# A change to a kernel

A Trainium2 kernel in raw Bass. Each change is traced through the code before it is run; then its result is given, and at the end why.

## The inputs

From the reference program:

~~~python
kernel_name = 'mk_sandwich_d2_jaxref_r8_4b14be'
~~~

The reference program's inputs, by name, type and shape:

~~~text
L0_attn_seq: float32 [2, 2048, 128]
L0_attn_norm_w: float32 [128]
L0_attn_w_qkv: float32 [128, 3072]
L0_attn_pm_k: float32 [16, 16, 64]
L0_attn_pm_v: float32 [16, 16, 64]
L0_attn_w_out: float32 [1024, 128]
L0_attn_b_out: float32 [128]
L0_ffn_g1: float32 [128]
L0_ffn_g2: float32 [128]
L0_ffn_Wq: float32 [128, 128]
L0_ffn_Wkc: float32 [32, 128]
L0_ffn_Wvc: float32 [32, 128]
L0_ffn_Wo: float32 [128, 128]
L0_ffn_Wr: float32 [8, 128]
L0_ffn_expert_bias: float32 [8]
L0_ffn_sW1: float32 [128, 128]
L0_ffn_sW2: float32 [128, 128]
L0_ffn_sW3: float32 [128, 128]
L0_ffn_eW1: float32 [8, 128, 128]
L0_ffn_eW2: float32 [8, 128, 128]
L0_ffn_eW3: float32 [8, 128, 128]
L1_attn_Wq: float32 [2, 128, 128]
L1_attn_Wk: float32 [128, 128]
L1_attn_Wv: float32 [128, 128]
L1_attn_Wo: float32 [128, 256]
L1_ffn_router_W: float32 [128, 8]
L1_ffn_router_b: float32 [8]
L1_ffn_ln_g: float32 [8, 128]
L1_ffn_ln_b: float32 [8, 128]
L1_ffn_W1: float32 [8, 128, 512]
L1_ffn_b1: float32 [8, 512]
L1_ffn_W2: float32 [8, 512, 128]
L1_ffn_b2: float32 [8, 128]
~~~

## The kernel

This version passes the check below. Parts that the changes do not touch are left out, as marked.

~~~python
import numpy as np
import concourse.bass as bass
import concourse.mybir as mybir
from contextlib import ExitStack
F32 = mybir.dt.float32
F32R = mybir.dt.float32r
BF16 = mybir.dt.bfloat16
U32 = mybir.dt.uint32
ALU = mybir.AluOpType
ACT = mybir.ActivationFunctionType
AXX = mybir.AxisListType.X
P = 128
D = 128
BATCH = 2
SEQ = 2048
TILES = BATCH * SEQ // P
BT = SEQ // P
BLK = 512
BPT = BLK // P
# ... lines 20 to 32 left out
    def sb(self, name, shape, dt=F32):
        return self.ctx.enter_context(self.nc.sbuf_tensor(self.prefix + name, shape, dt))
# ... lines 35 to 37 left out
    def sem(self, name):
        s = self.nc.alloc_semaphore(self.prefix + name)
        self.sems.append(s)
        return s
# ... lines 42 to 44 left out
def matmul_split(nc, out, lhs_hi, lhs_lo, rhs_hi, rhs_lo, start=True, stop=True):
    nc.tensor.matmul(out, lhs_hi, rhs_hi, start=start, stop=False)
    nc.tensor.matmul(out, lhs_lo, rhs_hi, start=False, stop=False)
    return nc.tensor.matmul(out, lhs_hi, rhs_lo, start=False, stop=stop)
# ... lines 49 to 67 left out
def local_attention(nc, dr, X, g):
    m = Mem(nc, "a_")
    with m:
# ... lines 71 to 81 left out
        with Mem(nc, "a0_") as t:
# ... lines 83 to 90 left out
            CT = TILES // CH
# ... lines 92 to 106 left out
            with nc.Block() as block:
# ... lines 108 to 123 left out
                def _(dve):
                    nc.vector.memset(eps[:, :], -0.5).then_inc(stat, 1)
                    def chunk(c):
                        at = 1 + c * CS
                        tiles = slice(c * CT, (c + 1) * CT)
# ... lines 129 to 154 left out
                def _(pool):
                    def power(c):
                        tiles = slice(c * CT, (c + 1) * CT)
# ... lines 158 to 196 left out
        pt = m.sb("pt", [P, H0 + 2, P])
# ... lines 198 to 206 left out
        zeroed = m.sem("zeroed")
# ... lines 208 to 219 left out
        exp_done = m.sem("exp_done")
# ... lines 221 to 261 left out
        with nc.Block() as block:
# ... lines 263 to 274 left out
            def _(dve):
# ... lines 276 to 302 left out
                def softmax_back(a, s):
                    T = a * ST + s
# ... lines 305 to 314 left out
                def out_read(a, s):
                    T = a * ST + s
# ... lines 317 to 325 left out
                def finish(a, s):
                    T = a * ST + s
# ... lines 328 to 371 left out
            def _(pool):
                def add(b, *gs):
# ... lines 374 to 418 left out
            def _(act):
                def high(b):
                    act.wait_ge(xt_mm, b + 1)
                    nc.scalar.activation(xth[:, :], turned_bank(b), ACT.Copy).then_inc(xth_ready, 1)
                def exps(a, s, j):
                    act.wait_ge(s_max, (a * ST + s) * QUADS + j + 1)
                    for k in range(8):
                        slot = 8 * j + k
                        nc.scalar.activation(e[:, s, slot, :], sbank[:, 2 * j + k // 4, k % 4 * KEYS0:(k % 4 + 1) * KEYS0],
                                             ACT.Exp, bias=mx[:, s, slot:slot + 1]).then_inc(exp_done, 1)
                def evacuate(a, s, *fills):
                    for i in fills:
                        F = (a * ST + s) * FILLS + i
                        kind, q = FILL[i]
                        act.wait_ge(fill_mm, F + 1)
                        nh = 2 if (kind, q) == ("pt", 4) else 4
                        to = pt if kind == "pt" else ot
                        nc.scalar.activation(to[:, 4 * q:4 * q + nh, :],
                                             filled_bank(a, s, i)[:, 0:nh * P].rearrange("p (a b) -> p a b", b=P),
                                             ACT.Copy).then_inc(fill_copied, 1)
                def values(b, c):
                    act.wait_ge(v_mm, b * 2 * ST + c + 1)
                    nc.scalar.activation(v[:, b % 3, c // 2, (c % 2) * 512:(c % 2) * 512 + 512], pbank[:, c % 2, :],
                                         ACT.Copy).then_inc(v_copied, 1)
# ... lines 443 to 471 left out
            def _(pe):
                ident, identb = g["ident"], g["identb"]
# ... lines 474 to 501 left out
                def scores(b, s, j):
                    T = b * ST + s
                    if T > 0:
                        pe.wait_ge(exp_done, (T - 1) * H0 + 8 * j + 8)
# ... lines 506 to 512 left out
                    for i in range(4):
                        for hf in range(2):
                            q0 = s * P + 64 * hf
                            for rg in range(2):
                                rows, half = slice(64 * rg, 64 * rg + 64), slice(64 * hf, 64 * hf + 64)
                                last = nc.tensor.matmul(sbank[half, 2 * j + rg, i * KEYS0:(i + 1) * KEYS0],
                                                        qt[rows, par(b), 4 * j + i, q0:q0 + 64],
                                                        kt[rows, par(b), 4 * j + i, 2 * s + hf, :],
                                                        start=False, stop=True, skip_group_check=True)
                    last.then_inc(s_mm, 1)
                def fill(a, s, *fills):
                    T = a * ST + s
                    for i in fills:
# ... lines 526 to 531 left out
                        if kind == "pt":
                            for k in range(4 if q < 4 else 2):
                                part = pb[:, s, 4 * q + k, :] if q < 4 else ppm[:, s, k * P:(k + 1) * P]
                                last = nc.tensor.transpose(bank[:, k * P:(k + 1) * P], part, ident[:, :])
                        else:
                            pe.wait_ge(fill_copied, T * FILLS + FILL.index(("pt", 2 * q + 1)) + 1)
                            if (s, q) == (0, 0):
                                pe.wait_ge(v_copied, (a + 1) * 2 * ST)
                            for pr in range(4 * q, 4 * q + 4):
                                for hh in range(2):
                                    h = 2 * pr + hh
                                    last = nc.tensor.matmul(
                                        bank[64 * hh:64 * hh + 64, (pr % 4) * P:(pr % 4 + 1) * P],
                                        v[:, a % 3, s, h * DH0:(h + 1) * DH0], pt[:, slot_of(h), :], start=True, stop=True)
                        last.then_inc(fill_mm, 1)
                def out_project(a, s):
                    T = a * ST + s
# ... lines 549 to 554 left out
                    for i in range(2):
                        last = nc.tensor.matmul(bank[:, 0:D], pt[:, H0 + i, :], pmvw[:, i, :], start=False, stop=(i == 1))
# ... lines 557 to 609 left out
class Stats:
    CHUNKS = 4
    CT = TILES // CHUNKS
# ... lines 613 to 624 left out
def stats_vector(nc, dve, X, S, eps2, mid=None):
    nc.vector.memset(S.half[:, :], -0.5).then_inc(S.step, 1)
    for c in range(S.CHUNKS):
        at = 1 + c * S.chunk_steps
        tiles = slice(c * S.CT, (c + 1) * S.CT)
        for i in range(tiles.start, tiles.stop):
            nc.vector.bn_stats(S.bst[:, i, :], X[:, i, :]).then_inc(S.step, 1)
        for i in range(tiles.start, tiles.stop):
            dve.wait_ge(S.step, at + i - tiles.start + 1)
            nc.vector.bn_aggr(S.mean[:, i, :], S.bst[:, i, :]).then_inc(S.step, 1)
        dve.wait_ge(S.step, at + 2 * S.CT)
        nc.vector.tensor_scalar(S.vt[:, tiles], S.mean[:, tiles, 1], 1e-5, eps2, ALU.add, ALU.mult).then_inc(S.step, 1)
        nc.vector.tensor_scalar(S.ve[:, 0, tiles], S.mean[:, tiles, 1], 1e-5, None, ALU.add).then_inc(S.step, 1)
        dve.wait_ge(S.step, at + 2 * S.CT + 2)
        nc.vector.tensor_tensor(S.ve[:, 1, tiles], S.vt[:, tiles], S.mean[:, tiles, 1], ALU.add).then_inc(S.step, 1)
    if mid:
        mid()
def stats_pool(nc, pool, S, rows=slice(0, 2)):
    n = rows.stop - rows.start
    for c in range(S.CHUNKS):
        tiles = slice(c * S.CT, (c + 1) * S.CT)
        pool.wait_ge(S.step, 1 + (c + 1) * S.chunk_steps)
        nc.gpsimd.tensor_tensor(S.rs[:, rows, tiles], S.ve[:, rows, tiles],
                                S.half[:, 0:n * S.CT].rearrange("p (a b) -> p a b", b=S.CT),
                                ALU.pow).then_inc(S.powed, 1)
HB = 4
DK = D // HB
QROWS = 3 * DK
SCALE_B = 1.0 / np.sqrt(np.float32(DK))
KT = SEQ // P
NCH = SEQ // BLK
# ... lines 656 to 662 stand in the diff
    with m:
        xn = m.sb("xn", [P, 2, BPT, D])
# ... lines 665 to 679 stand in the diff
        misc = m.ps("misc")
        r_done = m.sem("r_done")
        zeroed = m.sem("zeroed")
        xn_ready = m.sem("xn_ready")
        xt_mm = m.sem("xt_mm")
# ... lines 685 to 692 left out
        q_mm = m.sem("q_mm")
        q_hi = m.sem("q_hi")
        q_lo = m.sem("q_lo")
        p1_mm = m.sem("p1_mm")
        p1_max = m.sem("p1_max")
        m_neg = m.sem("m_neg")
        m_split = m.sem("m_split")
# ... lines 700 to 710 stand in the diff
        PAIRS_OF_TILES = KT // 2
        def pass_bank(r):
            return misc[:, :] if r % 3 == 2 else p1b[:, r % 3, :]
        def q_bank(hh):
# ... lines 715 to 725 stand in the diff
            return 3 if 1 <= g <= 5 else 2 if g == 6 else 0
        with nc.Block() as block:
# ... lines 728 to 737 stand in the diff
                        dve.wait_ge(xt_mm, n - 1)
                    for s in range(BPT):
                        tile = n * BPT + s
                        nc.vector.tensor_scalar(xn[:, i % 2, s, :], X[:, tile, :], S.mean[:, tile, 0:1],
                                                S.rr[:, tile:tile + 1], ALU.subtract, ALU.mult).then_inc(xn_ready, 1)
                def x_low(b, i):
                    dve.wait_ge(xh_ready, b * BB + i + 1)
                    cols = slice(i * BLK, (i + 1) * BLK)
                    nc.vector.tensor_tensor(xl[:, cols], stb[:, i, :], xh[:, cols].bitcast(F32),
                                            ALU.subtract).then_inc(xl_ready, 1)
                def kv_read(b, i):
                    n = b * BB + i
                    cols = slice(i * BLK, (i + 1) * BLK)
                    dve.wait_ge(kv_mm, n + 1)
                    if i >= 2:
                        dve.wait_ge(vt_mm, n - 1)
                    nc.vector.tensor_copy(vt[QROWS:P, i % 2, :], p1b[QROWS:P, i % 2, :]).then_inc(vt_ready, 1)
                    dve.wait_ge(k_hi, n + 1)
                    nc.vector.tensor_tensor(ks[DK:2 * DK, cols], p1b[DK:2 * DK, i % 2, :],
# ... lines 757 to 763 stand in the diff
                    norm(b, 1)
                    x_low(b, 0)
                    for i in range(BB):
                        if i + 2 < BB:
                            norm(b, i + 2)
                        if i + 1 < BB:
                            x_low(b, i + 1)
                        kv_read(b, i)
                        if i > 0:
# ... lines 773 to 783 stand in the diff
                        nc.vector.tensor_reduce(mxp[:, r // NCH, r % NCH:r % NCH + 1], pass_bank(r), AXX,
                                                ALU.max).then_inc(p1_max, 1)
                    dve.wait_ge(p1_max, V * P1 + P1)
                    nc.vector.tensor_reduce(negm[:, :, :].rearrange("p h t -> p (h t)"), mxp[:, :, :], AXX, ALU.max,
# ... lines 788 to 829 stand in the diff
                def x_high(b, i):
                    act.wait_ge(xt_mm, b * BB + i + 1)
                    nc.scalar.activation(xh[:, i * BLK:(i + 1) * BLK], stb[:, i, :], ACT.Copy).then_inc(xh_ready, 1)
                def load(b):
                    x_high(b, 0)
                    x_high(b, 1)
                    for i in range(BB):
                        if i + 2 < BB:
                            x_high(b, i + 2)
                        n = b * BB + i
                        act.wait_ge(kv_mm, n + 1)
                        act.wait_ge(vt_ready, n + 1)
# ... lines 842 to 872 stand in the diff
                            max_row(U + 1)
                    evacuate(U)
            @block.gpsimd
# ... lines 876 to 885 stand in the diff
                        last = nc.tensor.transpose(stb[:, i, s * P:(s + 1) * P], xn[:, i % 2, s, :], ident[:, :])
                    last.then_inc(xt_mm, 1)
                def turn_values(b, i):
                    n = b * BB + i
                    if i >= 2:
                        pe.wait_ge(v_ready, n - 1)
                    pe.wait_ge(vt_ready, n + 1)
                    for s in range(BPT):
                        last = nc.tensor.transpose(vbank(i)[:, s * DK:(s + 1) * DK], vt[QROWS:P, i % 2, s * P:(s + 1) * P],
                                                   ident[QROWS:P, QROWS:P])
                    last.then_inc(vt_mm, 1)
                def load(b):
                    turn_in(b, 0)
                    turn_in(b, 1)
                    for i in range(BB):
                        n = b * BB + i
                        cols = slice(i * BLK, (i + 1) * BLK)
# ... lines 903 to 908 left out
                        matmul_split(nc, p1b[:, i % 2, :], wkv[0][:, :], wkv[1][:, :], xh[:, cols],
                                     xl[:, cols]).then_inc(kv_mm, 1)
                        if i > 0:
                            turn_values(b, i - 1)
                    turn_values(b, BB - 1)
                    pe.wait_ge(k_lo, (b + 1) * BB)
# ... lines 915 to 966 stand in the diff
                    project(b * UNITS)
                    for r in range(P1):
                        first_pass(b * UNITS, r)
                    max_rows(b * UNITS)
                    for U, before, after in units_of(b):
# ... lines 972 to 979 stand in the diff
                                project(U + 1)
                            if gi == 1 and before:
                                post(U - 1)
                            for _ in range(passes_of(0, gi) if after else 0):
                                first_pass(U + 1, done)
                                done += 1
# ... lines 986 to 1000 stand in the diff
        w1, w2, wr, wo, ebias = w["w13"], w["w2"], w["wr"], w["wo"], w["ebias"]
        x2 = m.sb("x2", [P, TILES, D])
        nh = m.sb("nh", [P, TILES * P], F32R)
        nl = m.sb("nl", [P, TILES * P], F32R)
        lg = m.sb("lg", [P, TILES, NE])
        gate = m.sb("gate", [P, TILES, NE])
        with Mem(nc, "b2a_") as t:
# ... lines 1008 to 1036 left out
            with nc.Block() as block:
                @block.scalar
                def _(act):
                    with act.Fori(0, NBLK // GRP) as gi:
                        n = gi * GRP
                        for i in group:
                            nc.scalar.activation(aos[:, i, :, :], ao[:, bass.ds((n + i) * BPT, BPT), :],
                                                 ACT.Copy).then_inc(copied, 1)
                        for i in group:
                            act.wait_ge(at_mm, n + i + 1)
                            nc.scalar.activation(aot[:, i, :], bk[:, 2 * i, :], ACT.Copy).then_inc(at_ready, 1)
                        for i in group:
                            act.wait_ge(xt_mm, n + i + 1)
                            nc.scalar.activation(nh[:, bass.ds((n + i) * BLK, BLK)], bk[:, 2 * i, :],
                                                 ACT.Copy).then_inc(xh_done, 1)
                        for i in group:
                            act.wait_ge(l_mm, n + i + 1)
                            nc.scalar.activation(lt[:, i, :], bk[0:32, 2 * i + 1, :], ACT.Copy).then_inc(l_copied, 1)
                @block.gpsimd
                def _(pool):
                    with pool.Fori(0, NBLK // GRP) as gi:
                        pool.wait_ge(var_done, gi * GRP + GRP)
# ... lines 1059 to 1062 left out
                def _(dve):
                    with dve.Fori(0, NBLK // GRP) as gi:
                        n = gi * GRP
                        for i in group:
                            for s in range(BPT):
                                tile = bass.ds((n + i) * BPT + s, 1)
                                nc.vector.tensor_scalar(h[:, i, s, :], X[:, tile, :], S.mean[:, tile, 0], S.r[:, tile],
                                                        ALU.subtract, ALU.mult).then_inc(ln, 1)
                        for i in group:
# ... lines 1072 to 1074 left out
                            nc.vector.tensor_tensor(x2[:, blk, :], bk[:, 2 * i + 1, :].rearrange("p (a b) -> p a b", b=D),
                                                    h[:, i, :, :], ALU.add).then_inc(x2_done, 1)
                        for i in group:
                            blk = bass.ds((n + i) * BPT, BPT)
                            dve.wait_ge(x2_done, n + i + 1)
                            nc.vector.tensor_tensor(sq[:, i, :, :], x2[:, blk, :], x2[:, blk, :], ALU.mult)\
                                .then_inc(sq_done, 1)
                        for i in group:
                            dve.wait_ge(sq_done, n + i + 1)
                            nc.vector.tensor_reduce(ss[:, i, :], sq[:, i, :, :], AXX, ALU.add).then_inc(sum_done, 1)
                        for i in group:
                            dve.wait_ge(sum_done, n + i + 1)
                            nc.vector.tensor_scalar(sv[:, i, :], ss[:, i, :], 1.0 / D, 1e-6, ALU.mult,
                                                    ALU.add).then_inc(var_done, 1)
                        dve.wait_ge(powed, gi + 1)
                        for i in group:
                            nc.vector.tensor_tensor(xn[:, i, :, :], x2[:, bass.ds((n + i) * BPT, BPT), :],
                                                    r2[:, i, :, None].to_broadcast([P, BPT, D]),
                                                    ALU.mult).then_inc(xn_done, 1)
                        for i in group:
                            cols = bass.ds((n + i) * BLK, BLK)
                            dve.wait_ge(xh_done, n + i + 1)
                            nc.vector.tensor_tensor(nl[:, cols], bk[:, 2 * i, :], nh[:, cols].bitcast(F32),
                                                    ALU.subtract).then_inc(xl_done, 1)
                        for i in group:
                            dve.wait_ge(lt_mm, n + i + 1)
                            nc.vector.tensor_tensor(lg[:, bass.ds((n + i) * BPT, BPT), :],
                                                    bk[:, 2 * i, 0:BPT * 32].rearrange("p (a b) -> p a b", b=32)[:, :, 0:NE],
                                                    ebias[:, None, :].to_broadcast([P, BPT, NE]), ALU.add).then_inc(l_done, 1)
                @block.tensor
                def _(pe):
                    ident = g["ident"]
                    with pe.Fori(0, NBLK // GRP) as gi:
                        n = gi * GRP
                        for i in group:
                            pe.wait_ge(copied, n + i + 1)
                            for s in range(BPT):
                                last = nc.tensor.transpose(bk[:, 2 * i, s * P:(s + 1) * P], aos[:, i, s, :], ident[:, :])
# ... lines 1113 to 1119 left out
                        for i in group:
                            pe.wait_ge(xn_done, n + i + 1)
                            for s in range(BPT):
                                last = nc.tensor.transpose(bk[:, 2 * i, s * P:(s + 1) * P], xn[:, i, s, :], ident[:, :])
                            last.then_inc(xt_mm, 1)
                        for i in group:
                            cols = bass.ds((n + i) * BLK, BLK)
                            pe.wait_ge(xh_done, n + i + 1)
                            pe.wait_ge(xl_done, n + i + 1)
                            matmul_split(nc, bk[:, 2 * i + 1, :], wr[0][:, :], wr[1][:, :], nh[:, cols],
                                         nl[:, cols]).then_inc(l_mm, 1)
                        for i in group:
                            wait_alone(pe, l_copied, n + i + 1, g["passed_pe"])
                            for s in range(BPT):
                                last = nc.tensor.transpose(bk[:, 2 * i, s * 32:(s + 1) * 32], lt[:, i, s * P:(s + 1) * P],
                                                           ident[0:32, 0:32])
# ... lines 1136 to 1139 left out
        hh = m.sb("hh", [P, 2, BLK])
# ... lines 1141 to 1151 left out
        with nc.Block() as block:
# ... lines 1153 to 1166 left out
            def _(dve):
                router.vector(nc, dve)
                with dve.Fori(0, NBLK) as n:
                    def accumulate(i):
                        e = order[i]
                        dve.wait_ge(down_mm, n * NX + i + 1)
                        for s in range(BPT):
                            tile = bass.ds(n * BPT + s, 1)
                            src = db[:, i % 2, s * P:(s + 1) * P]
                            if i == 0:
                                nc.vector.tensor_tensor(acc[:, s, None, :], db[:, 0, None, s * P:(s + 1) * P],
                                                        x2[:, tile, :], ALU.add).then_inc(acc_done, 1)
                            else:
                                dve.wait_ge(acc_done, (n * NX + i) * BPT)
                                nc.vector.scalar_tensor_tensor(acc[:, s, :], src, gate[:, tile, e], acc[:, s, :],
                                                               ALU.mult, ALU.add).then_inc(acc_done, 1)
                    for i in range(NX):
# ... lines 1184 to 1187 left out
                        nc.vector.tensor_tensor(hh[:, i % 2, :], s1[:, i % 2, :], ub[:, 2 * (i % 2) + 1, :],
                                                ALU.mult).then_inc(h_done, 1)
# ... lines 1190 to 1195 left out
            def _(pe):
                with pe.Fori(0, NBLK) as n:
                    cols = bass.ds(n * BLK, BLK)
                    def up(i):
# ... lines 1200 to 1202 left out
                        for k in range(2):
                            matmul_split(nc, ub[:, 2 * (i % 2) + k, :], w1[0][:, k, e, :], w1[1][:, k, e, :],
                                         nh[:, cols], nl[:, cols]).then_inc(up_mm, 1)
# ... lines 1206 to 1219 left out
class FinishNorm:
# ... lines 1221 to 1231 left out
    def vector(self, nc, dve, n, acc, X, S):
# ... lines 1233 to 1239 left out
        nc.vector.tensor_scalar(self.ve[:, :], self.mv[:, :, 1], 1e-5, None, ALU.add).then_inc(self.step, 1)
# ... lines 1241 to 1269 left out
class Router:
    def __init__(self, m, g, lg, gate, softmax_first):
        T = TILES
# ... lines 1273 to 1293 left out
        T, step, exps, iota = TILES, self.step, self.exps, self.g["iota"]
# ... lines 1295 to 1325 left out
        for k, dst in ((0, gate), (1, oh)):
# ... lines 1327 to 1333 left out
def ffn_layer0(nc, dr, X, g):
    with Mem(nc, "b_") as m:
        ao = m.sb("ao", [P, TILES, D])
        wq = [m.sb(f"wq{k}", [P, HB, QROWS], F32R) for k in range(2)]
# ... lines 1338 to 1341 left out
        with Mem(nc, "b0_") as t:
            S = Stats(m, t, g)
# ... lines 1344 to 1350 left out
            hi = t.sem("hi")
            lo = t.sem("lo")
# ... lines 1353 to 1389 left out
def causal_attention(nc, dr, X, g):
    with Mem(nc, "c_") as m:
# ... lines 1392 to 1398 left out
        with Mem(nc, "c0_") as t:
            S = Stats(m, t, g)
# ... lines 1401 to 1404 left out
            hi = t.sem("hi")
            lo = t.sem("lo")
            with nc.Block() as block:
# ... lines 1408 to 1415 left out
                def _(dve):
                    def weights():
                        dve.wait_ge(w_in, 16)
                        for k in range(0, NW, 2):
                            src = raw[:, k, :].rearrange("p (n two) -> p n two", two=2)
                            dst = raw[:, k + 1, :].rearrange("p (n two) -> p n two", two=2)
# ... lines 1422 to 1436 left out
        xh = m.sb("xh", [P, 2, BLK], F32R)
        xl = m.sb("xl", [P, 2, BLK], F32R)
# ... lines 1439 to 1444 left out
        pt = m.sb("pt", [P, 2, BLK])
# ... lines 1446 to 1458 left out
        misc = m.ps("misc")
# ... lines 1460 to 1473 left out
        exp_done = m.sem("exp_done")
        pt_mm = m.sem("pt_mm")
        pt_copied = m.sem("pt_copied")
        pv_mm = m.sem("pv_mm")
# ... lines 1478 to 1489 left out
        R = 1 + HC
# ... lines 1491 to 1499 left out
        with nc.Block() as block:
            @block.vector
            def _(dve):
# ... lines 1503 to 1520 left out
                def rope_low(b, q):
                    dve.wait_ge(rope_hi, b * NR + q + 1)
                    cols = slice(q // R * BLK, (q // R + 1) * BLK)
# ... lines 1524 to 1581 left out
                with dve.Fori(0, BATCH) as b:
# ... lines 1583 to 1586 left out
                    for u in range(NU):
                        for c, ahead, complete in steps_of(u):
                            if c < chunks[u]:
# ... lines 1590 to 1594 left out
                                gi = (first[u] + c) % 2
# ... lines 1596 to 1661 left out
            def _(pe):
                ident, identb = g["ident"], g["identb"]
# ... lines 1664 to 1692 left out
                def scores(b, u, c):
# ... lines 1694 to 1697 left out
                    qs = slice(qt * P, (qt + 1) * P)
                    wd = max(2, tiles_of(u, c)) * P
                    ks = slice(c * BLK, c * BLK + wd)
# ... lines 1701 to 1703 left out
                    if diag:
                        d0 = (tiles_of(u, c) - 1) * P
                        last = nc.tensor.matmul(sb4[:, k % 4, d0:d0 + P], identb[:, :], mask[:, :], start=False, stop=True,
                                                skip_group_check=True)
# ... lines 1708 to 1717 left out
                def values(b, u, c):
                    k = first[u] + c
                    pe.wait_ge(pt_copied, b * NC + k + 1)
                    if c == 0 and u > 0:
                        pe.wait_ge(o_ready, b * NU + u)
                    nt = tiles_of(u, c)
                    for a in range(nt):
                        last = nc.tensor.matmul(pv[:, 0:D], pt[:, k % 2, a * P:(a + 1) * P], v[:, c * BPT + a, :],
                                                start=(c == 0 and a == 0), stop=(c == chunks[u] - 1 and a == nt - 1))
                    last.then_inc(pv_mm, 1)
# ... lines 1728 to 1764 left out
def ffn_layer1(nc, dr, X, g, out):
    with Mem(nc, "d_") as m:
# ... lines 1767 to 1774 left out
        S = Stats(m, m, g)
# ... lines 1776 to 1797 left out
        hi = m.sem("hi")
        lo = m.sem("lo")
# ... lines 1800 to 1811 left out
        summed = m.sem("summed")
# ... lines 1813 to 1821 left out
        with nc.Block() as block:
# ... lines 1823 to 1863 left out
            def _(dve):
# ... lines 1865 to 1873 left out
                def low(n):
                    for i in group:
                        cols = slice((n + i) * BLK, (n + i + 1) * BLK)
# ... lines 1877 to 1924 left out
                with dve.Fori(0, NBLK) as n:
                    tiles = [bass.ds(n * BPT + s, 1) for s in range(BPT)]
# ... lines 1927 to 1948 left out
            def _(pe):
                ident = g["ident"]
                for n in firsts:
# ... lines 1952 to 1967 left out
                    for i in group:
                        cols = slice((n + i) * BLK, (n + i + 1) * BLK)
# ... lines 1970 to 1982 left out
                with pe.Fori(0, NBLK) as n:
                    cols = bass.ds(n * BLK, BLK)
# ... lines 1985 to 2017 left out
def host_layout(a):
# ... lines 2019 to 2043 left out
    wq, wkc, wvc = a["L0_ffn_Wq"].T, a["L0_ffn_Wkc"].T, a["L0_ffn_Wvc"].T
# ... lines 2045 to 2072 left out
        g = {"ident": gm.sb("ident", [P, P]), "identb": gm.sb("identb", [P, P], BF16), "iota": gm.sb("iota", [P, NE]),
             "passed_dve": gm.sem("passed_dve"), "passed_pe": gm.sem("passed_pe")}
# ... lines 2075 to 2089 left out
~~~

## The check

Each version is built for the chip and then run in the instruction-level simulator with its race detector on. The run must end, and the outputs must be finite and agree with the reference within bounds. A version can fail by a data race, a semaphore race, a deadlock, NaN or inf, wrong values, a read of memory that it has not written, or a refusal by the build. The simulator fills memory that was never written with NaN and refuses most reads of bytes that still belong to an earlier tile.

## Change 1, to the kernel above

~~~diff
--- before.py
+++ after.py
@@ -656,7 +656,11 @@
 NE = 8
 UNITS = 2 * BB
 P1 = 2 * BPT * NCH
-RING = 4
+RING = 6
+UQ = 256
+UT = UQ // P
+SUMS = 3
+PAIR_SUMS = KT // 2 - 1
 GRP = 4
 def mqa_attention(nc, dr, X, g, S, wq, wkv, ao):
     m = Mem(nc, "b1_")
@@ -665,15 +669,17 @@
         xh = m.sb("xh", [P, SEQ], F32R)
         xl = m.sb("xl", [P, SEQ], F32R)
         ks = m.sb("ks", [QROWS + 2, SEQ], F32R)
-        qs = [m.sb(f"qs{w}", [QROWS + 2, 2, BLK], F32R) for w in range(2)]
+        qs = [m.sb(f"qs{w}", [QROWS + 2, HB, UQ], F32R) for w in range(2)]
         vt = m.sb("vt", [P, 2, BLK])
-        v1 = m.sb("v1", [P, KT, DK + 1])
-        pt = m.sb("pt", [P, RING, 2, BLK])
-        mxp = m.sb("mxp", [P, 2 * BPT, NCH])
-        negm = m.sb("negm", [P, 2, BPT])
-        mt = m.sb("mt", [P, BPT, 2 * DK])
-        ots = m.sb("ots", [P, BLK])
-        rd = m.sb("rd", [P, BPT, 2])
+        v1 = m.sb("v1", [P, KT, DK])
+        ones = m.sb("ones", [P, DK])
+        pt = m.sb("pt", [P, RING, HB, UQ])
+        psum = m.sb("psum", [P, SUMS, HB, UQ])
+        mxp = m.sb("mxp", [P, HB * UT, NCH])
+        negm = m.sb("negm", [P, HB, UT])
+        mt = m.sb("mt", [P, UT, HB * DK])
+        ots = m.sb("ots", [P, 2, UQ])
+        rd = m.sb("rd", [P, UT, HB])
         p1b = m.ps("p1b", 2)
         stb = m.ps("stb", 4)
         pvb = m.ps("pvb")
@@ -700,11 +706,13 @@
         mt_mm = m.sem("mt_mm")
         m_row0 = m.sem("m_row0")
         m_row1 = m.sem("m_row1")
+        summed = m.sem("summed")
+        den_mm = m.sem("den_mm")
         st_mm = m.sem("st_mm")
         exp_done = m.sem("exp_done")
         pv_mm = m.sem("pv_mm")
-        pv_evac0 = m.sem("pv_evac0")
-        pv_evac1 = m.sem("pv_evac1")
+        den_last = m.sem("den_last")
+        pv_evac = m.sem("pv_evac")
         post_mm = m.sem("post_mm")
         rd_done = m.sem("rd_done")
         post_done = m.sem("post_done")
@@ -715,11 +723,13 @@
             return p1b[:, hh, :]
         def vbank(i):
             return misc if i % 2 == 0 else pvb
+        def sums_with(T):
+            return T // KT * PAIR_SUMS + min(T % KT // 2 + 1, PAIR_SUMS)
         def units_of(b):
             for u in range(UNITS):
                 yield b * UNITS + u, u > 0, u + 1 < UNITS
         def block_of(U):
-            return U % UNITS // 2
+            return U % UNITS
         def passes_of(half, g):
             if half == 0:
                 return 3 if 2 <= g <= 6 else 0
@@ -728,10 +738,9 @@
             @block.vector
             def _(dve):
                 nc.vector.memset(ks[QROWS:QROWS + 2, :].bitcast(F32), 1.0).then_inc(zeroed, 1)
-                nc.vector.memset(v1[:, :, DK:DK + 1], 1.0).then_inc(zeroed, 1)
+                nc.vector.memset(ones[:, :], 1.0).then_inc(zeroed, 1)
                 nc.vector.memset(mt[:, :, :], 0.0).then_inc(zeroed, 1)
-                nc.vector.memset(ots[:, :], 0.0).then_inc(zeroed, 1)
-                dve.wait_ge(zeroed, 4)
+                dve.wait_ge(zeroed, 3)
                 def norm(b, i):
                     n = b * BB + i
                     if i >= 2:
@@ -757,7 +766,7 @@
                                             ks[DK:2 * DK, cols].bitcast(F32), ALU.subtract).then_inc(k_lo, 1)
                 def v_read(b, i):
                     dve.wait_ge(vt_mm, b * BB + i + 1)
-                    nc.vector.tensor_copy(v1[:, i * BPT:(i + 1) * BPT, 0:DK],
+                    nc.vector.tensor_copy(v1[:, i * BPT:(i + 1) * BPT, :],
                                           vbank(i)[:, 0:BPT * DK].rearrange("p (a b) -> p a b", b=DK)).then_inc(v_ready, 1)
                 def load(b):
                     norm(b, 0)
@@ -773,11 +782,11 @@
                             v_read(b, i - 1)
                     v_read(b, BB - 1)
                 def q_low(V):
-                    for hh in range(2):
-                        dst = qs[V % 2][2 * DK:3 * DK, hh, :]
-                        dve.wait_ge(q_hi, V * 2 + hh + 1)
-                        nc.vector.tensor_tensor(dst, q_bank(hh)[2 * DK:3 * DK, :], dst.bitcast(F32),
-                                                ALU.subtract).then_inc(q_lo, 1)
+                    for hp in range(2):
+                        dst = qs[V % 2][2 * DK:3 * DK, 2 * hp:2 * hp + 2, :]
+                        dve.wait_ge(q_hi, V * 2 + hp + 1)
+                        nc.vector.tensor_tensor(dst, q_bank(hp)[2 * DK:3 * DK, :].rearrange("p (h q) -> p h q", h=2),
+                                                dst.bitcast(F32), ALU.subtract).then_inc(q_lo, 1)
                 def maxima(V):
                     for r in range(P1):
                         dve.wait_ge(p1_mm, V * P1 + r + 1)
@@ -788,42 +797,34 @@
                                             negate=True).then_inc(m_neg, 1)
                     dve.wait_ge(m_neg, V + 1)
                     nt = negm[:, :, :].rearrange("p h t -> p t h")
-                    hi, lo = mt[:, :, 0:2 * DK:DK], mt[:, :, 1:2 * DK:DK]
+                    hi, lo = mt[:, :, 0:HB * DK:DK], mt[:, :, 1:HB * DK:DK]
                     nc.vector.tensor_copy(hi.bitcast(F32R), nt).then_inc(m_split, 1)
                     dve.wait_ge(m_split, V * 2 + 1)
                     nc.vector.tensor_tensor(lo.bitcast(F32R), nt, hi, ALU.subtract).then_inc(m_split, 1)
                     dve.wait_ge(mt_mm, V + 1)
-                    nc.vector.tensor_copy(qs[V % 2][QROWS:QROWS + 2, 0, :], misc[0:2, :]).then_inc(m_row0, 1)
-                def evacuate(U):
-                    dve.wait_ge(pv_mm, (U + 1) * KT)
-                    if U > 0:
-                        dve.wait_ge(post_mm, U)
-                    nc.vector.tensor_copy(ots[0:DK + 1, :], pvb[0:DK + 1, :]).then_inc(pv_evac0, 1)
+                    for h in (0, 1):
+                        nc.vector.tensor_copy(qs[V % 2][QROWS:QROWS + 2, h, :], misc[h * DK:h * DK + 2, 0:UQ]).then_inc(m_row0, 1)
                 def post(U):
-                    b, n, w = U // UNITS, block_of(U), U % 2
+                    b, n = U // UNITS, block_of(U)
+                    tiles = slice(b * BT + n * UT, b * BT + (n + 1) * UT)
                     dve.wait_ge(post_mm, U + 1)
-                    o = misc[:, :].rearrange("p (t h c) -> p t h c", t=BPT, h=2)
-                    nc.vector.reciprocal(rd[:, :, :], o[:, :, :, DK]).then_inc(rd_done, 1)
+                    o = misc[:, :].rearrange("p (t k h c) -> p t k h c", t=UT, k=2, h=HB)
+                    nc.vector.reciprocal(rd[:, :, :], o[:, :, 1, :, 0]).then_inc(rd_done, 1)
                     dve.wait_ge(rd_done, U + 1)
-                    for t in range(BPT):
-                        dst = ao[:, b * BT + n * BPT + t, w * 64:w * 64 + 64]
-                        nc.vector.tensor_tensor(dst.rearrange("p (h c) -> p h c", h=2), o[:, t, :, 0:DK],
-                                                rd[:, t, :, None].to_broadcast([P, 2, DK]),
-                                                ALU.mult).then_inc(post_done, 1)
+                    nc.vector.tensor_tensor(ao[:, tiles, :].rearrange("p t (h c) -> p t h c", h=HB), o[:, :, 0, :, :],
+                                            rd[:, :, :, None].to_broadcast([P, UT, HB, DK]),
+                                            ALU.mult).then_inc(post_done, 1)
                 for b in range(BATCH):
                     load(b)
                     q_low(b * UNITS)
                     maxima(b * UNITS)
                     for U, before, after in units_of(b):
-                        if before:
-                            evacuate(U - 1)
                         if after:
                             q_low(U + 1)
                         if before:
                             post(U - 1)
                         if after:
                             maxima(U + 1)
-                    evacuate(U)
                     post(U)
             @block.scalar
             def _(act):
@@ -842,31 +843,37 @@
                         nc.scalar.activation(ks[0:QROWS, i * BLK:(i + 1) * BLK], p1b[0:QROWS, i % 2, :],
                                              ACT.Copy).then_inc(k_hi, 1)
                 def q_high(V):
-                    for hh in range(2):
-                        act.wait_ge(q_mm, V * 2 + hh + 1)
-                        nc.scalar.activation(qs[V % 2][0:QROWS, hh, :], q_bank(hh)[0:QROWS, :], ACT.Copy).then_inc(q_hi, 1)
+                    for hp in range(2):
+                        act.wait_ge(q_mm, V * 2 + hp + 1)
+                        nc.scalar.activation(qs[V % 2][0:QROWS, 2 * hp:2 * hp + 2, :],
+                                             q_bank(hp)[0:QROWS, :].rearrange("p (h q) -> p h q", h=2),
+                                             ACT.Copy).then_inc(q_hi, 1)
                 def max_row(V):
                     act.wait_ge(mt_mm, V + 1)
-                    nc.scalar.activation(qs[V % 2][QROWS:QROWS + 2, 1, :], misc[DK:DK + 2, :], ACT.Copy).then_inc(m_row1, 1)
+                    for h in (2, 3):
+                        nc.scalar.activation(qs[V % 2][QROWS:QROWS + 2, h, :], misc[h * DK:h * DK + 2, 0:UQ],
+                                             ACT.Copy).then_inc(m_row1, 1)
                 def evacuate(U):
-                    act.wait_ge(pv_mm, (U + 1) * KT)
+                    act.wait_ge(den_last, U + 1)
                     if U > 0:
                         act.wait_ge(post_mm, U)
-                    nc.scalar.activation(ots[64:64 + DK + 1, :], pvb[64:64 + DK + 1, :], ACT.Copy).then_inc(pv_evac1, 1)
+                    nc.scalar.activation(ots[:, :, :], pvb[:, :].rearrange("p (k q) -> p k q", k=2), ACT.Copy).then_inc(pv_evac, 1)
                 for b in range(BATCH):
                     load(b)
                     q_high(b * UNITS)
                     max_row(b * UNITS)
                     for U, before, after in units_of(b):
-                        if before:
-                            evacuate(U - 1)
                         for i in range(KT):
                             T = U * KT + i
                             act.wait_ge(st_mm, T + 1)
                             if T >= RING:
                                 act.wait_ge(pv_mm, T - RING + 1)
-                            nc.scalar.activation(pt[:, i % RING, :, :], stb[:, 2 * (i % 2):2 * (i % 2) + 2, :], ACT.Exp,
+                                act.wait_ge(summed, sums_with(T - RING))
+                            nc.scalar.activation(pt[:, T % RING, :, :].rearrange("p (b h) q -> p b (h q)", b=2),
+                                                 stb[:, 2 * (i % 2):2 * (i % 2) + 2, :], ACT.Exp,
                                                  scale=float(SCALE_B)).then_inc(exp_done, 1)
+                            if i == 1 and before:
+                                evacuate(U - 1)
                             if i == 1 and after:
                                 q_high(U + 1)
                         if after:
@@ -876,10 +883,18 @@
             def _(pool):
                 nc.gpsimd.tensor_tensor(S.r, S.ve[:, 0, :], S.half[:, :], ALU.pow).then_inc(r_done, 1)
                 pool.wait_ge(r_done, 1)
+                for U in range(BATCH * UNITS):
+                    for k in range(PAIR_SUMS):
+                        T, n = U * KT + 2 * k, U * PAIR_SUMS + k
+                        pool.wait_ge(exp_done, T + 2)
+                        if n >= SUMS:
+                            pool.wait_ge(den_mm, n - SUMS + 1)
+                        nc.gpsimd.tensor_tensor(psum[:, n % SUMS, :, :], pt[:, T % RING, :, :], pt[:, (T + 1) % RING, :, :],
+                                                ALU.add).then_inc(summed, 1)
             @block.tensor
             def _(pe):
                 ident = g["ident"]
-                pe.wait_ge(zeroed, 4)
+                pe.wait_ge(zeroed, 3)
                 def turn_in(b, i):
                     for s in range(BPT):
                         pe.wait_ge(xn_ready, (b * BB + i) * BPT + s + 1)
@@ -915,52 +930,77 @@
                     pe.wait_ge(v_ready, (b + 1) * BB)
                 def project(V):
                     n = block_of(V)
-                    cols = slice(n * BLK, (n + 1) * BLK)
+                    cols = slice(n * UQ, (n + 1) * UQ)
                     if V > 0:
                         pe.wait_ge(p1_max, V * P1)
-                    for hh in range(2):
-                        h = 2 * (V % 2) + hh
-                        matmul_split(nc, q_bank(hh)[0:QROWS, :], wq[0][:, h, :], wq[1][:, h, :], xh[:, cols],
-                                     xl[:, cols]).then_inc(q_mm, 1)
+                    for hp in range(2):
+                        for hh in range(2):
+                            h = 2 * hp + hh
+                            last = matmul_split(nc, q_bank(hp)[0:QROWS, hh * UQ:(hh + 1) * UQ], wq[0][:, h, :], wq[1][:, h, :],
+                                                xh[:, cols], xl[:, cols])
+                        last.then_inc(q_mm, 1)
                 def first_pass(V, r):
                     if r == 0:
                         pe.wait_ge(q_lo, V * 2 + 2)
                     if r == 2 and V > 1:
-                        pe.wait_ge(post_done, (V - 1) * BPT)
+                        pe.wait_ge(post_done, V - 1)
                     if r >= 3:
                         pe.wait_ge(p1_max, V * P1 + r - 2)
-                    hh, t, c = r // (BPT * NCH), (r // NCH) % BPT, r % NCH
-                    nc.tensor.matmul(pass_bank(r), qs[V % 2][0:QROWS, hh, t * P:(t + 1) * P],
+                    h, t, c = r // (UT * NCH), (r // NCH) % UT, r % NCH
+                    nc.tensor.matmul(pass_bank(r), qs[V % 2][0:QROWS, h, t * P:(t + 1) * P],
                                      ks[0:QROWS, c * BLK:(c + 1) * BLK], start=True, stop=True).then_inc(p1_mm, 1)
                 def max_rows(V):
                     pe.wait_ge(m_split, V * 2 + 2)
-                    for t in range(BPT):
-                        last = nc.tensor.transpose(misc[0:2 * DK, t * P:(t + 1) * P], mt[:, t, :], ident[:, :])
+                    for t in range(UT):
+                        last = nc.tensor.transpose(misc[:, t * P:(t + 1) * P], mt[:, t, :], ident[:, :])
                     last.then_inc(mt_mm, 1)
                 def scores(U, i):
                     if i == 0:
-                        pe.wait_ge(m_row0, U + 1)
-                        pe.wait_ge(m_row1, U + 1)
+                        pe.wait_ge(m_row0, 2 * U + 2)
+                        pe.wait_ge(m_row1, 2 * U + 2)
                     if U * KT + i >= 2:
                         pe.wait_ge(exp_done, U * KT + i - 1)
-                    for hh in range(2):
-                        last = nc.tensor.matmul(stb[:, 2 * (i % 2) + hh, :], ks[:, i * P:(i + 1) * P], qs[U % 2][:, hh, :],
+                    for hp in range(2):
+                        last = nc.tensor.matmul(stb[:, 2 * (i % 2) + hp, :], ks[:, i * P:(i + 1) * P],
+                                                qs[U % 2][:, 2 * hp:2 * hp + 2, :].rearrange("p h q -> p (h q)"),
                                                 start=True, stop=True)
                     last.then_inc(st_mm, 1)
                 def values(U, i):
+                    T = U * KT + i
                     if i == 0 and U > 0:
-                        pe.wait_ge(pv_evac0, U)
-                        pe.wait_ge(pv_evac1, U)
-                    pe.wait_ge(exp_done, U * KT + i + 1)
-                    for hh in range(2):
-                        last = nc.tensor.matmul(pvb[64 * hh:64 * hh + DK + 1, :], v1[:, i, :], pt[:, i % RING, hh, :],
+                        pe.wait_ge(pv_evac, U)
+                    pe.wait_ge(exp_done, T + 1)
+                    for h in range(HB):
+                        last = nc.tensor.matmul(pvb[h * DK:(h + 1) * DK, 0:UQ], v1[:, i, :], pt[:, T % RING, h, :],
                                                 start=(i == 0), stop=(i == KT - 1), skip_group_check=True)
                     last.then_inc(pv_mm, 1)
+                def sums(U, k):
+                    n = U * PAIR_SUMS + k
+                    pe.wait_ge(summed, n + 1)
+                    for h in range(HB):
+                        last = nc.tensor.matmul(pvb[h * DK:(h + 1) * DK, UQ:2 * UQ], ones[:, :], psum[:, n % SUMS, h, :],
+                                                start=False, stop=False, skip_group_check=True)
+                    last.then_inc(den_mm, 1)
+                def last_sums(U):
+                    for i in (KT - 2, KT - 1):
+                        for h in range(HB):
+                            last = nc.tensor.matmul(pvb[h * DK:(h + 1) * DK, UQ:2 * UQ], ones[:, :],
+                                                    pt[:, (U * KT + i) % RING, h, :], start=False, stop=(i == KT - 1),
+                                                    skip_group_check=True)
+                    last.then_inc(den_last, 1)
+                def close(U):
+                    values(U, KT - 2)
+                    values(U, KT - 1)
+                    sums(U, PAIR_SUMS - 1)
+                    last_sums(U)
                 def post(U):
-                    pe.wait_ge(pv_evac0, U + 1)
-                    pe.wait_ge(pv_evac1, U + 1)
-                    for t in range(BPT):
-                        last = nc.tensor.transpose(misc[:, t * P:t * P + P], ots[:, t * P:(t + 1) * P], ident[:, :])
+                    pe.wait_ge(pv_evac, U + 1)
+                    if U > 0:
+                        pe.wait_ge(post_done, U)
+                    for t in range(UT):
+                        for k in range(2):
+                            last = nc.tensor.transpose(misc[:, (2 * t + k) * P:(2 * t + k + 1) * P],
+                                                       ots[:, k, t * P:(t + 1) * P], ident[:, :])
                     last.then_inc(post_mm, 1)
                 for b in range(BATCH):
                     load(b)
@@ -972,8 +1012,7 @@
                         done = 0
                         for gi in range(PAIRS_OF_TILES):
                             if gi == 0 and before:
-                                values(U - 1, KT - 2)
-                                values(U - 1, KT - 1)
+                                close(U - 1)
                             scores(U, 2 * gi)
                             scores(U, 2 * gi + 1)
                             if gi == 0 and after:
@@ -986,15 +1025,16 @@
                             if gi > 0:
                                 values(U, 2 * gi - 2)
                                 values(U, 2 * gi - 1)
+                            if gi > 1:
+                                sums(U, gi - 2)
                             if gi == PAIRS_OF_TILES - 1 and after:
                                 max_rows(U + 1)
                             for _ in range(passes_of(1, gi) if after else 0):
                                 first_pass(U + 1, done)
                                 done += 1
-                    values(U, KT - 2)
-                    values(U, KT - 1)
+                    close(U)
                     post(U)
-                    pe.wait_ge(post_done, (b + 1) * UNITS * BPT)
+                    pe.wait_ge(post_done, (b + 1) * UNITS)
 def ffn_mixture(nc, dr, X, g, S, w, ao):
     m = Mem(nc, "b2_")
     with m:
~~~

### Trace

1. Inventory in diff order.
   - Constants: `RING` 4→6, new `UQ`=256, `UT`=2, `SUMS`=3, `PAIR_SUMS`=7.
   - Buffers: `qs` by four heads, `v1` loses its ones column, new `ones` and `psum`; `pt`, `mxp`, `negm`, `mt`, `ots`, `rd` reshaped.
   - Semaphores: new `summed`, `den_mm`, `den_last`, `pv_evac`; the two old evacuation semaphores go.
   - Helpers: `sums_with`, `block_of`.
   - Vector: memsets, `v_read`, `q_low`, `maxima`, `post`; its evacuation is removed.
   - Scalar: `q_high`, `max_row`, `evacuate`, exp waits.
   - Pool: a pair-sum loop.
   - Tensor: `project`, `first_pass`, `max_rows`, `scores`, `values`, `sums`, `last_sums`, `close`, `post`, loop placement, final wait.

2. Counts. `UNITS` = 8 blocks of 256 queries is 2048. `P1` = 32, and `HB*UT*NCH` = 4·2·4 = 32. `passes_of` gives 15 in half 0, and 5·3+2 = 17 in half 1, total 32. `mxp` row `r // NCH` = h·2+t, matching `negm` as (h t).

3. Space. `pt` is 6·4·256·4 = 24576 bytes against 16384, and `psum` is 12288. The growth is about 20 KiB. Known buffers of this scope come to roughly 85 KiB, with `X` and `ao` at 16 KiB each; the weights are left out, so no exact total forms. Nothing printed approaches 208 KiB. PSUM stays at 2+4+1+1 = 8 banks.

4. `project`: two heads share bank `q_bank(hp)`, each group with start=True. Does the second clear the first? It clears bits and not data, and head 0 has finished its three matmuls. Bank reuse is covered by `pe.wait_ge(p1_max, V * P1)`. `q_mm` increments once per bank, as `q_high` expects with `V * 2 + hp + 1`.

5. `qs[V % 2]` for U+1 overwrites what `scores(U-1, ...)` read. `q_high(U+1)` waits `q_mm` from `project(U+1)`, issued after those scores, and matmuls complete in program order per the Trainium skill's TensorE page. `first_pass` r=0 waits `q_lo, V * 2 + 2`, so both readers of `p1b` are finished.

6. `max_rows`: `mt[:, t, :]` is 128 wide, and hi/lo sit at columns 32h and 32h+1. The transposes put them on partitions 32h and 32h+1 of `misc`, columns 0:256. Vector reads quadrants 0 and 1, Scalar quadrants 2 and 3: the PSUM page counts collisions per bank × quadrant, so these concurrent reads do not collide. Each side increments twice per unit, and `scores` waits `2 * U + 2` on both. U=0 gives 2; U=15 gives 32. `mt` is not rewritten before `dve.wait_ge(mt_mm, V + 1)`.

7. `misc` turnover. In unit U: row copies of U are drained by `scores(U,0)`; `post(U-1)` at gi=1 writes it and Vector reads it; `first_pass(U+1, 2)` waits `post_done, V - 1` = U, which is posts 0..U-1. For U=8, V=9 the wait is 8, already met. `max_rows(U+1)` waits `m_split`, after all maxima. At batch end, `post(7)` waits `post_done` 7, then the tensor queue waits 8 before `load(1)`.

8. Pool pairs. Pair n=7U+k reads tiles T, T+1 after `exp_done, T + 2`. Slot n%3 is reused after `den_mm, n - SUMS + 1`, which is `sums` of n-3. `sums` waits `summed, n + 1`. Over a unit, gi 2..7 does pairs 0..5 and `close` does pair 6; `last_sums` adds tiles 14 and 15. All 16 tiles are counted once.

9. Ring. Exp of T writes slot T%6 last used by T-6. Values are covered by `pv_mm, T - RING + 1`. For T-6 with index 0, `sums_with` is 7U+1; index 13 gives 7U+7. Index 14 or 15 has no pool reader, but `last_sums` reads those slots, and neither `pv_mm` nor `summed` covers that. Is it a race? The overwriting exps are (U,4) and (U,5), which wait `st_mm` for scores issued at gi=2, after `close(U-1)`. In-order matmul completion orders it. Also Scalar has already passed `evacuate(U-1)`, which waits `den_last`.

10. Accumulation in `pvb`. `values(U,0)` with start clears bits for quadrant h over the whole bank, including columns 256:512. `sums(U,0)` comes at gi=2, later than `values(U,0)` at gi=1, so its first write overwrites old sums and then accumulates. Within a batch, no start=True follows in that quadrant until `values(U+1,0)`, which waits `pv_evac, U + 1`. Each head writes its own 32 partitions, so clears do not touch each other. Output start 96 is a legal column tile (0/32/64/96). How the builder picks the tile is not printed; `skip_group_check=True` covers the interleaving.

11. Deadlock by hand at a unit edge. Tensor: `close(U-1)`, scores (U,0),(U,1), `project(U+1)`, scores (U,2),(U,3), `post(U-1)`, values (U,0). Scalar: exp 0, exp 1, `evacuate(U-1)`, `q_high(U+1)`, exp 2. Exp (U,0) needs pair 5 of U-1 (its T-6 is index 10); that pair needs exp 11 and `den_mm` of pair 2, done at gi=4. Evacuation needs `den_last` from `close(U-1)`, already issued, and `post_mm` U-1. Scores (U,3) needs exp (U,1) only. `post(U-1)` needs evacuation after exp 1, so no cycle. Pair 6 of U-1 needs exp 13 and `den_mm` of pair 3, done at gi=5. Vector does `q_low(U+1)`, `post(U-1)`, `maxima(U+1)` in the order that the tensor queue feeds them.

12. `post`. `misc` is (t k h c) = 2·2·4·32 = 512, matching transposes at (2t+k)·128. k=1, c=0 is the denominator; `ones` replicates it over 32 partitions. The multiply has three free dims with one PSUM input, which fits the 3-D patterns. `ao` columns h·32+c are the old head order. Is `rd` overwritten too early by `post(7)` directly after `post(6)`? `post_mm` 8 comes only after the tensor queue waits `post_done` 7.

13. Reads before writes: `ones` and `mt` are ordered by `zeroed` 3; `v1` has 32 columns, all written by `v_read`; `ots` is written whole from a fully written `pvb`. `evacuate` reuse of `ots` waits `post_mm, U`. Pool takes only SBUF operands. The exp view (b h) q matches two banks of two heads.

14. Weighing. No fault was found. The riskiest access is the direct read of tiles 14 and 15 in `last_sums`, closed by `act.wait_ge(st_mm, T + 1)` behind `close(U - 1)`, and the shared `pvb` bank, closed by `start=(i == 0)` preceding `sums`. The remaining doubt is unseen space and builder rules for the output at partition 96. The version is expected to pass.

Verdict before the run: it passes the check (chance of passing: 85 in 100).

### Result

The version passed the check. It also gave the right result on a Trainium2 chip.

## Why change 1 passed

A near version failed with a data race:

~~~text
PsumBankConflict: PSUM bank conflict (core 0): PE WRITE(mb1_misc) and the earlier DVE READ(mb1_misc) both use PSUM bank 7, partitions 0-31, and nothing orders them: the earlier instruction is DVE instruction #1181 and engine PE is only synchronized with DVE instructions through #1179.
Prior Instruction I-9237 : DVE TensorTensor wait:S[mb1_rd_done]>=7 out=[dt.float32@mb_ao_set+1536:[[4096, 128], [1, 256]]] in=[dt.float32@mb1_misc_set:[[512, 128], [256, 2], [1, 128]], dt.float32@mb1_rd_set:[[8, 128], [1, 8], [0, 32]]] op=AluOpType.mult  update:S[mb1_post_done]++1
[cut]
~~~

From that version to this one:

~~~diff
--- before.py
+++ after.py
@@ -996,4 +996,6 @@
                 def post(U):
                     pe.wait_ge(pv_evac, U + 1)
+                    if U > 0:
+                        pe.wait_ge(post_done, U)
                     for t in range(UT):
                         for k in range(2):
~~~

The easiest place to break is `misc` at the end of a batch. Within a batch, `first_pass(U+1, 2)` waits `post_done, V - 1`, which is U. So before the tensor queue reaches `post(U)`, Vector has finished `post(U-1)`. The last unit has no `after`, so no first pass runs, and only `if U > 0: pe.wait_ge(post_done, U)` keeps `post(7)` from writing `misc` under Vector's reads for `post(6)`.

The near version lacked those two lines. Its message names that pair: the Vector multiply behind `S[mb1_rd_done]>=7`, which is `post(6)`, and a PE write to bank 7. PE was synchronized with Vector only through #1179, and the read is #1181. Its remaining wait, `pv_evac, U + 1`, comes from Scalar, whose `evacuate(7)` waits `post_mm` 7. That shows the transposes are done, not Vector's read.

In the kernel before the change, Vector's own `evacuate(U)` followed `post(U - 1)` in its queue and raised `pv_evac0`, on which PE waited. The change moved evacuation to Scalar and removed that link. The deciding rule, from the message and the PSUM page alike, is that a tensor write and a Vector read of one bank and quadrant must be ordered.

The trace in hindsight. The forecast was right. Step 7 decided it: it separates the `first_pass` wait inside a batch from "`post(7)` waits `post_done` 7" at the batch end, and step 12 reuses that wait for `rd`. Step 14 ranks `last_sums` and the shared `pvb` bank as riskiest and leaves out `misc`, where the near version failed. The recounts of the ring, the pair sums, the passes and the banks hold. Step 3 had no full space total and step 10 left the column tile at partition 96 to the builder. The pass settles both for the build, and the separate chip run gave the right result.

To carry over. When an evacuation moves to another engine, check which earlier reads on the old engine its semaphore also covered, above all in the last iteration, where waits attached to next-unit work do not run.
